# A change to a kernel

A Trainium2 kernel in raw Bass. Each change is traced through the code before it is run; then its result is given, and at the end why.

## The inputs

From the reference program:

~~~python
kernel_name = 'mk_seq_preln_d1_jaxref_r4_9e2440'
~~~

The reference program's inputs, by name, type and shape:

~~~text
L0_attn_x: float32 [2, 1024, 512]
L0_attn_wq: float32 [512, 512]
L0_attn_wk: float32 [512, 128]
L0_attn_wv: float32 [512, 128]
L0_attn_wo: float32 [512, 512]
L0_ffn_gate_W_packed: int32 [4096, 256]
L0_ffn_gate_scales: float32 [4096, 16]
L0_ffn_up_W_packed: int32 [4096, 256]
L0_ffn_up_scales: float32 [4096, 16]
L0_ffn_down_W_packed: int32 [512, 2048]
L0_ffn_down_scales: float32 [512, 128]
~~~

## The kernel

This version passes the check below. Parts that the changes do not touch are left out, as marked.

~~~python
from contextlib import ExitStack
import concourse.bass as bass
import numpy as np
from concourse import mybir
F32 = mybir.dt.float32
F32R = mybir.dt.float32r
BF16 = mybir.dt.bfloat16
FP8 = mybir.dt.float8e5
I32 = mybir.dt.int32
U32 = mybir.dt.uint32
ALU = mybir.AluOpType
ACT = mybir.ActivationFunctionType
AX_X = mybir.AxisListType.X
P = 128
B, T, D = 2, 1024, 512
HEADS, KV_HEADS, HD = 16, 4, 32
REP = HEADS // KV_HEADS
KV = KV_HEADS * HD
MLP, QBLOCK = 4096, 32
TILES = B * T // P
QT_TILES = T // P
DC = D // P
BANK = 512
EPS = 1e-5
MASKED = -1e30
VW = 2 * HD + 1
GELU_C, GELU_A = 0.7978845608028654, 0.044715
GROUP = 2 * P
GROUPS = MLP // GROUP
CHUNKS = B * T // BANK
WORDS = D // 2 * GROUP // P
CODE_SCALE = float(2 ** 14)
class Slots:
    def __init__(self, count, period, first, lag, lead=0):
        self.count, self.period, self.first, self.lag, self.lead = count, period, first, lag, lead
    def run(self, eng, emit):
        loops = (self.count - self.first) // self.period
        for j in range(-self.lead, self.first):
            emit(0, j)
        with eng.Fori(0, loops) as k:
            for j in range(self.first, self.first + self.period):
                emit(k, j)
        for j in range(self.first, self.count + self.lag - loops * self.period):
            emit(loops, j)
    def live(self, k, j):
        return not isinstance(k, int) or 0 <= self.period * k + j < self.count
def wait(eng, sem, value):
    if not isinstance(value, int) or value > 0:
        eng.wait_ge(sem, value)
def block_kernel(nc, x_in, wq_in, wk_in, wv_in, wo_in, rope_in, codes_in, scales_in, out):
    with ExitStack() as ctx:
        def sem(name):
            return ctx.enter_context(nc.semaphore(name))
        def in_scope(scope):
            return lambda name, cols, dt=F32: scope.enter_context(nc.sbuf_tensor(name, [P, cols], dt))
        sb = in_scope(ctx)
# ... lines 57 to 60 left out
        causal = sb("causal", P, BF16)
        causal_t = sb("causal_t", BANK, BF16)
        stats = sb("stats", 2 * 6)
        mean_var = sb("mean_var", 4 * 2)
# ... lines 65 to 67 left out
        xn = [sb(f"xn{r}", D) for r in range(2)]
        lhs_hi = [sb(f"lhs_hi{r}", D, F32R) for r in range(2)]
        lhs_lo = [sb(f"lhs_lo{r}", D, F32R) for r in range(2)]
        neg_part = [sb(f"neg_part{r}", REP * 2) for r in range(2)]
        neg_max = sb("neg_max", REP)
        max_parts = [sb(f"max_parts{r}", REP * 2, F32R) for r in range(4)]
        inv_sum = [sb(f"inv_sum{r}", REP) for r in range(2)]
        with ExitStack() as scope_c:
            sb = in_scope(scope_c)
            q_nat = sb("q_nat", KV_HEADS * TILES * P)
            wo_hi = sb("wo_hi", DC * D, F32R)
            wo_lo = sb("wo_lo", DC * D, F32R)
            attn = [sb(f"attn{r}", D) for r in range(2)]
            with ExitStack() as scope_ab:
                sb = in_scope(scope_ab)
                v_parts = sb("v_parts", KV_HEADS * TILES * VW, F32R)
                k_stack = sb("k_stack", KV_HEADS * TILES * P, F32R)
                with ExitStack() as scope_a:
                    sb = in_scope(scope_a)
                    W = D + 2 * KV
                    w_hi = sb("w_hi", DC * W, F32R)
                    w_lo = sb("w_lo", DC * W, F32R)
                    rope = sb("rope", TILES * 4 * HD)
                    qk_raw = [sb(f"qk_raw{r}", D + KV) for r in range(2)]
                    by_cos = [sb(f"by_cos{r}", D + KV) for r in range(2)]
                    by_sin = [sb(f"by_sin{r}", D + KV) for r in range(2)]
                    k_nat = [sb(f"k_nat{r}", KV) for r in range(2)]
                    k_parts = [sb(f"k_parts{r}", 4 * KV, F32R) for r in range(2)]
                sb = in_scope(scope_ab)
                k_blocks = sb("k_blocks", T, F32R)
                v_blocks = sb("v_blocks", QT_TILES * VW, F32R)
                probs = [sb(f"probs{r}", BANK) for r in range(4)]
                probs_hi = [sb(f"probs_hi{r}", BANK, F32R) for r in range(4)]
                probs_lo = [sb(f"probs_lo{r}", BANK, F32R) for r in range(4)]
                out_t = [sb(f"out_t{r}", BANK) for r in range(2)]
                part_hi = [sb(f"part_hi{r}", P) for r in range(2)]
                part_lo = [sb(f"part_lo{r}", P) for r in range(2)]
                q_parts = [sb(f"q_parts{r}", REP * 4 * HD, F32R) for r in range(4)]
                q_stack = [sb(f"q_stack{r}", REP * P, F32R) for r in range(QT_TILES)]
            with ExitStack() as scope_d:
                sb = in_scope(scope_d)
                xt_hi = sb("xt_hi", DC * B * T, F32R)
                xt_lo = sb("xt_lo", DC * B * T, F32R)
                wg_hi, wg_lo = [None, None], [None, None]
                wg_hi[0] = sb("wg_hi0", 6 * WORDS, F32R)
                wg_lo[0] = sb("wg_lo0", 6 * WORDS, F32R)
                codes = sb("codes", 3 * WORDS, I32)
                scales = sb("scales", 3 * WORDS)
                bits_a = sb("bits_a", WORDS, U32)
                bits_b = sb("bits_b", WORDS, U32)
                w_full = sb("w_full", 2 * WORDS)
        sb = in_scope(ctx)
        wg_hi[1] = sb("wg_hi1", 6 * WORDS, F32R)
        wg_lo[1] = sb("wg_lo1", 6 * WORDS, F32R)
        act_hi = [sb(f"act_hi{r}", BANK, F32R) for r in range(4)]
        act_lo = [sb(f"act_lo{r}", BANK, F32R) for r in range(4)]
        y_buf = [sb(f"y_buf{r}", BANK) for r in range(2)]
        psum = ctx.enter_context(nc.psum_tensor("psum", [P, 8 * BANK], F32))
        def bank(n, cols=BANK, at=0):
            return psum[:, n * BANK + at:n * BANK + at + cols]
        x_in_dma = [sem("x_in_dma0"), sem("x_in_dma1")]
        w_dma, rope_dma, wo_dma = sem("w_dma"), sem("rope_dma"), sem("wo_dma")
# ... lines 130 to 137 left out
        b_by_query, b_part_max, b_max, b_max_hi, b_max_parts, b_mt_ps, b_mt_sb = (sem("b_" + n) for n in (
            "by_query", "part_max", "max", "max_hi", "max_parts", "mt_ps", "mt_sb"))
        b_by_key, b_exp, b_pv = sem("b_by_key"), sem("b_exp"), sem("b_pv")
        b_hi = [sem("b_hi_even"), sem("b_hi_odd")]
        b_lo = [sem("b_lo_even"), sem("b_lo_odd")]
        b_k_dma, b_v_dma = ([sem(f"b_{n}_dma{group}") for group in range(3)] for n in "kv")
        b_out_sb, b_out_ps, b_inv, b_scaled, b_out = (sem("b_" + n) for n in (
            "out_sb", "out_ps", "inv", "scaled", "out"))
# ... lines 146 to 150 left out
        d_gate, d_up, d_square, d_inner, d_tanh, d_gelu, d_y, d_y_hi, d_y_lo, d_down, d_acc = (
            sem("d_" + n) for n in ("gate", "up", "square", "inner", "tanh", "gelu", "y", "y_hi", "y_lo", "down",
                                    "acc"))
        out_dma = sem("out_dma")
        waits_of_pool, waits_of_dve = sem("waits_of_pool"), sem("waits_of_dve")
        passed = {}
        def wait_apart(eng, sem, value):
            wait(eng, sem, value)
            if not isinstance(value, int):
                eng.sem_inc(passed[eng.engine])
        def f32(ap):
            return ap.bitcast(F32)
        def by_g(ap, cols):
            return ap.rearrange("p (g c) -> p g c", g=KV_HEADS, c=cols)
        w_raw = q_nat[:, 0:DC * W]
        wo_raw = [t[:] for t in (*xn, *attn)]
        A = Slots(TILES, period=4, first=6, lag=4)
        def v_part(t, part):
            return by_g(v_parts[:], TILES * VW)[:, :, bass.ds(t * VW + part * HD, HD)]
        def x_tile(t):
            return x_res[:, bass.ds(t * D, D)]
        ORDER = (0, 7, 1, 6, 2, 5, 3, 4)
        PLACE = [ORDER.index(i) for i in range(QT_TILES)]
        FIRST_CHUNK = [sum(i + 1 for i in ORDER[:place]) for place in range(QT_TILES)]
        BLOCK_GROUPS = ((0, 2), (2, 5), (5, 8))
        GROUP_OF = {first: group for group, (first, _) in enumerate(BLOCK_GROUPS)}
        PAIR_CHUNKS = QT_TILES * (QT_TILES + 1) // 2
        UNITS = KV_HEADS * B * QT_TILES
        BS = Slots(KV_HEADS * B * PAIR_CHUNKS, period=PAIR_CHUNKS, first=9, lag=9, lead=27)
        LEAD_PARTS, LEAD_QUERIES, LEAD_BY_QUERY, LEAD_MAXIMA = 27, 21, 15, 5
        def chunk(k, j):
            c = j % PAIR_CHUNKS
            place = max(n for n in range(QT_TILES) if FIRST_CHUNK[n] <= c)
            pair = k + j // PAIR_CHUNKS
            return pair, ORDER[place], c - FIRST_CHUNK[place], QT_TILES * pair + place, PAIR_CHUNKS * k + j
        def unit_at(k, j):
            if not BS.live(k, j):
                return None
            pair, i, kb, u, _ = chunk(k, j)
            return (pair, i, u) if kb == 0 else None
        def units_before(k, j):
            if isinstance(k, int):
                j = min(j, PAIR_CHUNKS * (UNITS // QT_TILES - k))
                if PAIR_CHUNKS * k + j <= 0:
                    return 0
            return chunk(k, j - 1)[3] + 1
        def n_parts(i):
            return -(-(i + 1) * P // BANK)
        def pieces_of(i):
            out = []
            for c in range(n_parts(i)):
                keys = min((i + 1) * P - c * BANK, BANK)
                heads = min(REP, BANK // keys)
                out += [(range(h, h + heads), c, c * BANK, keys) for h in range(0, REP, heads)]
            return out
        PIECES_BEFORE = [sum(len(pieces_of(i)) for i in ORDER[:place]) for place in range(QT_TILES + 1)]
        def wo_part(k, j):
            return j + 8 if isinstance(k, int) and k == 0 and -8 <= j < DC - 8 else None
        def pieces_at(k, j):
            if not BS.live(k, j):
                return None, [], False
            pair, i, kb, u, _ = chunk(k, j)
            p = [(PIECES_BEFORE[-1] * pair + n, n % 2, *rest) for n, rest in enumerate(
                pieces_of(i), PIECES_BEFORE[PLACE[i]])]
            return (pair, i, u), p[len(p) * kb // (i + 1):len(p) * (kb + 1) // (i + 1)], kb == i
        C = Slots(TILES, period=4, first=5, lag=4)
        def first_piece(k, j):
            return {3: 0, 13: 1, 15: 2}.get(C.period * k + j) if isinstance(k, int) else None
        GROUP_ITEMS = CHUNKS * 2
        DS = Slots(GROUPS * GROUP_ITEMS, period=2 * GROUP_ITEMS, first=GROUP_ITEMS, lag=2)
        PIECE_AT = {2: 0, 4: 1, 6: 2}
        def piece(k, j):
            if j % GROUP_ITEMS in PIECE_AT and DS.live(k, j + GROUP_ITEMS):
                m = PIECE_AT[j % GROUP_ITEMS]
                g = j // GROUP_ITEMS + 1
                return m, g % 2, 6 * k + 3 * g + m
            return None
        def columns(buf, m):
            return buf[:, m * 2 * WORDS:(m + 1) * 2 * WORDS]
        CONSTS_A = 15
        def half_count(k, j):
            return PAIR_CHUNKS // 2 * k + j // 2 + 1
        block = ctx.enter_context(nc.Block())
        @block.sync
        def _(sp):
# ... lines 236 to 247 left out
            def load_group(g):
                sp.dma_start(codes[:], codes_in[bass.ds(g, 1), :, :].rearrange("g p w -> (g p) w")
                             ).then_inc(codes_dma, 16)
                sp.dma_start(scales[:], scales_in[bass.ds(g, 1), :, :].rearrange("g s w -> (g s) w").unsqueeze(1)
                             .broadcast_to([P // 16, 16, 3 * WORDS])).then_inc(scales_dma, 16)
            load_group(0)
# ... lines 254 to 256 left out
            for j in range(CHUNKS):
                sp.wait_ge(d_acc, 4 * ((GROUPS - 1) * CHUNKS + j + 1))
                sp.dma_start(out[j * BANK:(j + 1) * BANK, :].rearrange("(n p) d -> p n d", p=P),
                             x_res[:, j * 4 * D:(j + 1) * 4 * D].rearrange("p (n d) -> p n d", n=4)
                             ).then_inc(out_dma, 16)
            sp.wait_ge(out_dma, 16 * CHUNKS)
        @block.gpsimd
        def _(pool):
# ... lines 265 to 270 left out
            for r in range(2):
                first = by_g(k_parts[r][:], P)[:, :, 0:HD]
                pool.memset(f32(first), 0.0).then_inc(consts, 1)
            pool.wait_ge(consts, 7)
            for r in range(2):
                pool.memset(f32(by_g(k_parts[r][:], P)[:, :, 0:2]), 1.0).then_inc(consts, 1)
            v_ones = v_parts[:].rearrange("p (b c) -> p b c", c=VW)[:, :, VW - 1:VW]
            pool.memset(f32(v_ones), 1.0).then_inc(consts, 1)
            for m in (ident[:], ident_bf[:]):
# ... lines 280 to 288 left out
            def inverse_deviation(t, r, mean_sem, veps_sem, rstd_sem):
                wait_apart(pool, mean_sem, t + 1)
                pool.tensor_scalar(var_eps[:, r:r + 1], mean_var[:, 2 * r + 1:2 * r + 2], EPS, None,
                                   ALU.add).then_inc(veps_sem, 1)
                pool.wait_ge(veps_sem, t + 1)
                pool.tensor_tensor(rstd[:, r:r + 1], var_eps[:, r:r + 1], minus_half[:],
                                   ALU.pow).then_inc(rstd_sem, 1)
            def slot_a(k, j):
# ... lines 297 to 299 left out
                if A.live(k, j - 3):
# ... lines 301 to 303 left out
                    cos, sin = (s[r][:].rearrange("p (h a d) -> p h a d", a=2, d=HD // 2) for s in (by_cos, by_sin))
                    q_out = q_nat[:].rearrange("p (g c) -> p g c", g=KV_HEADS)[:, :, bass.ds(t * P, P)]
                    k_out = k_nat[r][:].rearrange("p (h a d) -> p h a d", a=2, d=HD // 2)
                    for a in range(2):
# ... lines 308 to 315 left out
                    wait_apart(pool, a_kt_ps, t - 1)
                    slots = k_parts[r][:].rearrange("p (g s d) -> p g s d", g=KV_HEADS, s=4)
                    k_in = k_nat[r][:].rearrange("p (g d) -> p g d", d=HD)
                    twice = k_nat[r][:].rearrange("p (g d) -> p g d", d=HD).unsqueeze(2).broadcast_to(
                        [P, KV_HEADS, 2, HD])
                    pool.tensor_copy(slots[:, :, 1:3, :], twice).then_inc(a_k_hi, 1)
                    pool.wait_ge(a_k_hi, t + 1)
                    pool.tensor_tensor(slots[:, :, 3, :], k_in, f32(slots[:, :, 1, :]),
                                       ALU.subtract).then_inc(a_k_parts, 1)
            A.run(pool, slot_a)
            pool.wait_ge(a_kt_sb, TILES)
            for r in range(4):
                pool.memset(f32(q_parts[r][:].rearrange("p (h c) -> p h c", h=REP)[:, :, 0:HD]), 0.0).then_inc(consts, 1)
            pool.wait_ge(consts, CONSTS_A + 4)
            def query_parts(pair, i, u):
                wait_apart(pool, b_qt_ps, u - 3)
                slots = q_parts[PLACE[i] % 4][:].rearrange("p (h s d) -> p h s d", h=REP, s=4)
                q_in = q_nat[:, bass.ds((QT_TILES * pair + i) * P, P)].rearrange("p (h d) -> p h d", h=REP)
                pool.tensor_copy(slots[:, :, 1::2, :], q_in.unsqueeze(2).broadcast_to([P, REP, 2, HD])
                                 ).then_inc(b_q_hi, 1)
                wait_apart(pool, b_q_hi, u + 1)
                pool.tensor_tensor(slots[:, :, 2, :], q_in, f32(slots[:, :, 1, :]),
                                   ALU.subtract).then_inc(b_q_parts, 1)
            def load_blocks(pair, dst, src, cols, group, done):
                first, end = BLOCK_GROUPS[group]
                pool.dma_start(dst[:, first * cols:end * cols],
                               src[:, bass.ds((QT_TILES * pair + first) * cols, (end - first) * cols)]
                               ).then_inc(done[group], 16)
            pool.wait_ge(a_rope, TILES)
            for group in range(3):
                load_blocks(0, k_blocks, k_stack, P, group, b_k_dma)
                load_blocks(0, v_blocks, v_parts, VW, group, b_v_dma)
            def reload(k, j, lag, used, dst, src, cols, done):
                if not (BS.live(k, j - lag) and BS.live(k, j - lag + PAIR_CHUNKS)):
                    return
                pair, i, kb, u, n = chunk(k, j - lag)
                for group, (first, end) in enumerate(BLOCK_GROUPS):
                    last_user = [tile for tile in ORDER if tile >= first][-1]
                    if (i, kb) == (last_user, min(last_user, end - 1)):
                        pool.wait_ge(used, n + 1)
                        load_blocks(pair + 1, dst, src, cols, group, done)
            def slot_b(k, j):
                if unit := unit_at(k, j + LEAD_PARTS):
                    query_parts(*unit)
                if BS.live(k, j - 1) and j % 2 == 1:
                    r = (j - 1) % 4
                    n = PAIR_CHUNKS * k + j - 1
                    pool.wait_ge(b_hi[0], half_count(k, j - 1))
                    pool.tensor_tensor(probs_lo[r][:], probs[r][:], f32(probs_hi[r][:]),
                                       ALU.subtract).then_inc(b_lo[0], 1)
                reload(k, j, 1, b_by_key, k_blocks, k_stack, P, b_k_dma)
                reload(k, j, 4, b_pv, v_blocks, v_parts, VW, b_v_dma)
                if BS.live(k, j - 9):
                    pair, i, kb, u, n = chunk(k, j - 9)
                    if kb == i:
                        wait_apart(pool, b_scaled, u + 1)
                        pool.tensor_tensor(q_nat[:, bass.ds((QT_TILES * pair + i) * P, P)], part_hi[PLACE[i] % 2][:], part_lo[PLACE[i] % 2][:],
                                           ALU.add).then_inc(b_out, 1)
            BS.run(pool, slot_b)
            pool.wait_ge(b_out, KV_HEADS * TILES)
            def weights_low(m, buf, n):
                pool.wait_ge(d_w_hi, n + 1)
                pool.tensor_tensor(columns(wg_lo[buf], m), w_full[:], f32(columns(wg_hi[buf], m)),
                                   ALU.subtract).then_inc(d_w_lo, 1)
            def slot_c(k, j):
                t = C.period * k + j
                if C.live(k, j - 2):
                    inverse_deviation(t - 2, j % 2, c_mean, c_veps, c_rstd)
                if (m := first_piece(k, j)) is not None:
                    weights_low(m, 0, m)
            C.run(pool, slot_c)
            def slot_d(k, j):
                s = DS.period * k + j
                if p := piece(k, j):
                    weights_low(*p)
                if DS.live(k, j):
                    pool.wait_ge(d_y_hi, s + 1)
                    pool.tensor_tensor(act_lo[j % 4][:], y_buf[j % 2][:], f32(act_hi[j % 4][:]),
                                       ALU.subtract).then_inc(d_y_lo, 1)
            DS.run(pool, slot_d)
        @block.scalar
        def _(act):
            w3 = w_raw.rearrange("p (c n) -> p c n", c=DC)
            for src, at, n in ((wq_in, 0, D), (wk_in, D, KV), (wv_in, D + KV, KV)):
                act.dma_start(w3[:, :, at:at + n], src.rearrange("(c p) n -> p c n", p=P)).then_inc(w_dma, 16)
            for b in range(B):
                act.dma_start(rope[:].rearrange("p (b n c) -> p b n c", b=B, n=QT_TILES)[:, b],
                              rope_in.rearrange("(n p) c -> p n c", p=P)).then_inc(rope_dma, 16)
            act.wait_ge(w_dma, 48)
            act.activation(w_hi[:], w_raw, ACT.Copy).then_inc(w_hi_done, 1)
            def slot_a(k, j):
                t = A.period * k + j
                if A.live(k, j - 1):
                    r = (j - 1) % 2
                    act.wait_ge(a_xt_ps, t)
                    wait(act, a_qkv_ps, t - 2)
                    act.activation(lhs_hi[r][:], bank(r), ACT.Copy).then_inc(a_xt_hi, 1)
                if A.live(k, j - 4):
                    act.wait_ge(a_kt_ps, t - 3)
                    act.activation(by_g(k_stack[:], B * T)[:, :, bass.ds((t - 4) * P, P)],
                                   by_g(bank(6 + j % 2), P), ACT.Copy).then_inc(a_kt_sb, 1)
                if A.live(k, j - 2):
                    r = j % 2
                    act.wait_ge(a_qkv_ps, t - 1)
                    wait(act, a_rope, t - 3)
                    act.activation(v_part(t - 2, 0),
                                   by_g(bank(3 + 2 * r, KV, KV), HD), ACT.Copy)
                    act.activation(qk_raw[r][:], psum[:, (2 + 2 * r) * BANK:(2 + 2 * r) * BANK + D + KV],
                                   ACT.Copy).then_inc(a_qkv_sb, 1)
            A.run(act, slot_a)
            def queries_out(pair, i, u):
                act.wait_ge(b_qt_ps, u + 1)
                act.activation(q_stack[i][:], bank(5), ACT.Copy).then_inc(b_qt_sb, 1)
            def maxima_out(pair, i, u):
                act.wait_ge(b_mt_ps, u + 1)
                act.activation(q_stack[i][0:2, :], psum[0:2, 5 * BANK:6 * BANK], ACT.Copy).then_inc(b_mt_sb, 1)
            def slot_b(k, j):
                if (c := wo_part(k, j)) is not None:
                    act.wait_ge(wo_dma, 16 * DC)
                    act.activation(wo_hi[:, c * D:(c + 1) * D], wo_raw[c], ACT.Copy).then_inc(wo_hi_done, 1)
                if BS.live(k, j):
                    pair, i, kb, u, n = chunk(k, j)
                    act.wait_ge(b_by_key, n + 1)
                    wait(act, b_pv, n - 3)
                    act.activation(probs[j % 4][:], bank(2 + j % 2), ACT.Exp).then_inc(b_exp, 1)
                    if j % 2 == 0:
                        act.wait_ge(b_exp, n + 1)
                        act.activation(probs_hi[j % 4][:], probs[j % 4][:], ACT.Copy).then_inc(b_hi[0], 1)
                if unit := unit_at(k, j + LEAD_MAXIMA):
                    maxima_out(*unit)
                if unit := unit_at(k, j + LEAD_QUERIES):
                    queries_out(*unit)
                if BS.live(k, j - 4):
                    pair, i, kb, u, n = chunk(k, j - 4)
                    if kb == i:
                        act.wait_ge(b_pv, n + 1)
                        wait(act, b_out_ps, u - 1)
                        act.activation(out_t[PLACE[i] % 2][0:VW, :], bank(4 + 3 * (PLACE[i] % 2))[0:VW, :],
                                       ACT.Copy).then_inc(b_out_sb, 1)
            BS.run(act, slot_b)
            act.wait_ge(b_out, KV_HEADS * TILES)
            def weights_high(m, buf, n):
                act.wait_ge(d_w, n + 1)
                act.activation(columns(wg_hi[buf], m), w_full[:], ACT.Copy).then_inc(d_w_hi, 1)
            def slot_c(k, j):
                t = C.period * k + j
                if C.live(k, j):
                    wait(act, c_at_ps, t - 1)
                    act.activation(by_g(attn[j % 2][:], P), by_g(q_nat[:], TILES * P)[:, :, bass.ds(t * P, P)],
                                   ACT.Copy).then_inc(c_attn, 1)
                if C.live(k, j - 1):
                    r = (j - 1) % 2
                    act.wait_ge(c_at_ps, t)
                    wait(act, c_proj, t - 2)
                    act.activation(lhs_hi[r][:], bank(r), ACT.Copy).then_inc(c_at_hi, 1)
                if C.live(k, j - 4):
                    act.wait_ge(c_xt_ps, t - 3)
                    act.activation(xt_hi[:].rearrange("p (c t) -> p c t", c=DC)[:, :, bass.ds((t - 4) * P, P)],
                                   bank(4 + j % 2).rearrange("p (c t) -> p c t", c=DC),
                                   ACT.Copy).then_inc(c_xt_hi, 1)
                if (m := first_piece(k, j)) is not None:
                    weights_high(m, 0, m)
            C.run(act, slot_c)
            def slot_d(k, j):
# ... lines 480 to 490 left out
                if DS.live(k, j):
                    act.wait_ge(d_y, s + 1)
                    wait(act, d_down, s - 3)
                    act.activation(act_hi[j % 4][:], y[:], ACT.Copy).then_inc(d_y_hi, 1)
            DS.run(act, slot_d)
        @block.vector
        def _(dve):
            passed[dve.engine] = waits_of_dve
            def moments(t, r, r4, stats_sem, mean_sem):
                st = stats[:, 6 * r:6 * r + 6]
                dve.bn_stats(st, x_tile(t)).then_inc(stats_sem, 1)
                wait_apart(dve, stats_sem, t + 1)
                dve.bn_aggr(mean_var[:, 2 * r4:2 * r4 + 2], st).then_inc(mean_sem, 1)
            def normalise(t, r, r4, xn_sem):
                dve.tensor_scalar(xn[r][:], x_tile(t), mean_var[:, 2 * r4:2 * r4 + 1], rstd[:, r4:r4 + 1],
                                  ALU.subtract, ALU.mult).then_inc(xn_sem, 1)
            def slot_a(k, j):
                t = A.period * k + j
                if A.live(k, j):
                    wait_apart(dve, x_in_dma[j // 2 % 2], 16 * (k + j // 4 + 1))
                    moments(t, j % 2, j % 4, a_stats, a_mean)
                if j == 0 and isinstance(k, int) and k == 0:
                    dve.wait_ge(w_hi_done, 1)
                    dve.tensor_tensor(w_lo[:], w_raw, f32(w_hi[:]), ALU.subtract).then_inc(w_lo_done, 1)
# ... lines 515 to 519 left out
                if A.live(k, j - 3):
# ... lines 521 to 524 left out
                    wait(dve, a_rotated, t - 4)
                    for i, (at, n) in enumerate(((0, HEADS), (D, KV_HEADS))):
                        for which, dst in enumerate((by_cos[r], by_sin[r])):
                            table = rope[:, bass.ds((t - 3) * 4 * HD + (2 * i + which) * HD, HD)]
                            last = dve.tensor_tensor(
# ... lines 530 to 533 left out
                if A.live(k, j - 1):
                    r = (j - 1) % 2
                    dve.wait_ge(a_xt_hi, t)
                    dve.tensor_tensor(lhs_lo[r][:], bank(r), f32(lhs_hi[r][:]), ALU.subtract).then_inc(a_xt_lo, 1)
            A.run(dve, slot_a)
            def row_maxima(unit, its_pieces, last):
# ... lines 540 to 546 left out
                if last:
                    dve.wait_ge(b_part_max, its_pieces[-1][0] + 1)
                    each = neg_part[PLACE[i] % 2][:].rearrange("p (h c) -> p h c", h=REP)[:, :, 0:n_parts(i)]
                    dve.tensor_reduce(neg_max[:], each, axis=AX_X, op=ALU.min).then_inc(b_max, 1)
                    dve.wait_ge(b_max, u + 1)
                    wait(dve, b_mt_ps, u - 3)
# ... lines 553 to 557 left out
            def slot_b(k, j):
                if (c := wo_part(k, j)) is not None:
                    part = slice(c * D, (c + 1) * D)
                    dve.wait_ge(wo_hi_done, c + 1)
                    dve.tensor_tensor(wo_lo[:, part], wo_raw[c], f32(wo_hi[:, part]),
                                      ALU.subtract).then_inc(wo_lo_done, 1)
                unit, its_pieces, last = pieces_at(k, j + LEAD_BY_QUERY)
                if unit:
                    row_maxima(unit, its_pieces, last)
                if BS.live(k, j - 1) and j % 2 == 0:
                    r = (j - 1) % 4
                    dve.wait_ge(b_exp, PAIR_CHUNKS * k + j)
                    dve.tensor_copy(probs_hi[r][:], probs[r][:]).then_inc(b_hi[1], 1)
                    dve.wait_ge(b_hi[1], half_count(k, j - 1))
                    dve.tensor_tensor(probs_lo[r][:], probs[r][:], f32(probs_hi[r][:]),
                                      ALU.subtract).then_inc(b_lo[1], 1)
                if BS.live(k, j - 7):
                    pair, i, kb, u, n = chunk(k, j - 7)
                    if kb == i:
                        out3 = bank(6, REP * VW).rearrange("p (h c) -> p h c", h=REP)
                        inv = inv_sum[PLACE[i] % 2]
                        dve.wait_ge(b_out_ps, u + 1)
                        dve.reciprocal(inv[:], out3[:, :, VW - 1]).then_inc(b_inv, 1)
                        dve.wait_ge(b_inv, u + 1)
                        wait(dve, b_out, u - 1)
                        inv3 = inv[:].unsqueeze(2).broadcast_to([P, REP, HD])
                        for dst, at in ((part_hi, 0), (part_lo, HD)):
                            last = dve.tensor_tensor(dst[PLACE[i] % 2][:].rearrange("p (h d) -> p h d", h=REP),
                                                     out3[:, :, at:at + HD], inv3, ALU.mult)
                        last.then_inc(b_scaled, 1)
# ... lines 588 to 612 left out
            def slot_c(k, j):
                t = C.period * k + j
                if C.live(k, j - 1):
                    r = (j - 1) % 2
                    dve.wait_ge(c_at_hi, t)
                    dve.tensor_tensor(lhs_lo[r][:], bank(r), f32(lhs_hi[r][:]), ALU.subtract).then_inc(c_at_lo, 1)
                if C.live(k, j - 3):
                    dve.wait_ge(c_rstd, t - 2)
# ... lines 621 to 636 left out
            def slot_d(k, j):
# ... lines 638 to 645 left out
                if DS.live(k, j):
# ... lines 647 to 650 left out
                    dve.scalar_tensor_tensor(y[:], y[:], 0.5, up, ALU.mult, ALU.mult).then_inc(d_y, 1)
                if j % 2 == 1 and DS.live(k, j - 2):
                    dve.wait_ge(d_down, s - 1)
                    for n in range(4):
                        tile = (j - 2) // 2 % CHUNKS * 4 + n
                        x = x_res[:, tile * D:(tile + 1) * D]
                        dve.tensor_tensor(x, x, bank(4 + n), ALU.add).then_inc(d_acc, 1)
            DS.run(dve, slot_d)
        @block.tensor
        def _(pe):
            pe.wait_ge(consts, CONSTS_A)
            pe.wait_ge(w_lo_done, 1)
            def split_product(dst, lhs, rhs, first=True, last=True, n=DC):
                for c in range(n):
                    for q, (a, b) in enumerate(((0, 0), (0, 1), (1, 0))):
                        mm = pe.matmul(dst, lhs(a, c), rhs(b, c), start=first and c == 0 and q == 0,
                                       stop=last and c == n - 1 and q == 2)
                return mm
            def slot_a(k, j):
                t = A.period * k + j
# ... lines 671 to 677 left out
                if A.live(k, j - 2):
# ... lines 679 to 682 left out
                    wait(pe, a_rope, t - 3)
                    for dst, at, n in ((bank(2 + 2 * r), 0, D), (bank(3 + 2 * r, 2 * KV), D, 2 * KV)):
                        mm = split_product(
                            dst, lambda a, c: (lhs_hi, lhs_lo)[a][r][:, c * P:(c + 1) * P],
                            lambda b, c: (w_hi, w_lo)[b][:, c * W + at:c * W + at + n])
                    mm.then_inc(a_qkv_ps, 1)
                if A.live(k, j - 4):
                    r = j % 2
# ... lines 691 to 697 left out
            def queries(pair, i, u, maxima_before):
                pe.wait_ge(b_q_parts, u + 1)
                wait(pe, b_qt_sb, u)
                wait(pe, b_mt_sb, maxima_before)
                for h in range(REP):
                    tr = pe.transpose(bank(5, P, h * P), f32(q_parts[PLACE[i] % 4][:, h * P:(h + 1) * P]), ident[:])
                tr.then_inc(b_qt_ps, 1)
            def maxima(pair, i, u, queries_before):
                pe.wait_ge(b_max_parts, u + 1)
                wait(pe, b_qt_sb, queries_before)
                wait(pe, b_mt_sb, u)
                for h in range(REP):
                    tr = pe.matmul(psum[0:2, 5 * BANK + h * P:5 * BANK + (h + 1) * P],
                                   max_parts[PLACE[i] % 4][:, 2 * h:2 * h + 2], ident_r[:], start=True, stop=True)
                tr.then_inc(b_mt_ps, 1)
            def scores_by_query(unit, its_pieces):
                pair, i, u = unit
                for n, r, heads, c, at, keys in its_pieces:
                    pe.wait_ge(b_qt_sb, u + 1)
                    wait(pe, b_part_max, n - 1)
                    diagonal = at + keys == (i + 1) * P
                    for place, h in enumerate(heads):
                        mm = pe.matmul(bank(r, keys, place * keys), q_stack[i][:, h * P:(h + 1) * P],
                                       k_stack[:, bass.ds(pair * T + at, keys)], start=True, stop=not diagonal)
                        if diagonal:
                            mm = pe.matmul(bank(r, P, (place + 1) * keys - P), ident_bf[:], causal[:],
                                           start=False, stop=True)
                    mm.then_inc(b_by_query, 1)
            def slot_b(k, j):
                if BS.live(k, j):
                    pair, i, kb, u, n = chunk(k, j)
                    if kb == 0:
                        pe.wait_ge(b_mt_sb, u + 1)
                    if kb in GROUP_OF and PLACE[i] < 2:
                        pe.wait_ge(b_k_dma[GROUP_OF[kb]], 16 * (pair + 1))
                    wait(pe, b_exp, n - 1)
                    mm = pe.matmul(bank(2 + j % 2), k_blocks[:, kb * P:(kb + 1) * P], q_stack[i][:],
                                   start=True, stop=kb != i)
                    if kb == i:
                        mm = pe.matmul(bank(2 + j % 2), ident_bf[:], causal_t[:], start=False, stop=True)
                    mm.then_inc(b_by_key, 1)
                unit, its_pieces, _ = pieces_at(k, j + LEAD_BY_QUERY)
                if unit:
                    scores_by_query(unit, its_pieces)
                if unit := unit_at(k, j + LEAD_MAXIMA):
                    maxima(*unit, units_before(k, j + LEAD_QUERIES))
                if unit := unit_at(k, j + LEAD_QUERIES):
                    queries(*unit, units_before(k, j + LEAD_MAXIMA + 1))
                if BS.live(k, j - 3):
                    pair, i, kb, u, n = chunk(k, j - 3)
                    if kb == 0:
                        wait(pe, b_out_sb, u - 1)
                    if kb in GROUP_OF and PLACE[i] < 2:
                        pe.wait_ge(b_v_dma[GROUP_OF[kb]], 16 * (pair + 1))
                    r = (j - 3) % 4
                    pe.wait_ge(b_lo[r % 2], half_count(k, j - 3))
                    for q, part in enumerate((probs_hi, probs_lo)):
                        mm = pe.matmul(bank(4 + 3 * (PLACE[i] % 2))[0:VW, :], v_blocks[:, kb * VW:(kb + 1) * VW], part[r][:],
                                       start=kb == 0 and q == 0, stop=kb == i and q == 1)
                    mm.then_inc(b_pv, 1)
                if BS.live(k, j - 6):
                    pair, i, kb, u, n = chunk(k, j - 6)
                    if kb == i:
                        pe.wait_ge(b_out_sb, u + 1)
                        wait(pe, b_scaled, u)
                        for h in range(REP):
                            tr = pe.transpose(bank(6, VW, h * VW), out_t[PLACE[i] % 2][0:VW, h * P:(h + 1) * P],
                                              ident[0:VW, 0:VW])
                        tr.then_inc(b_out_ps, 1)
            BS.run(pe, slot_b)
            pe.wait_ge(wo_lo_done, DC)
            pe.wait_ge(b_out, KV_HEADS * TILES)
            def slot_c(k, j):
                t = C.period * k + j
                if C.live(k, j - 1):
                    r = (j - 1) % 2
                    pe.wait_ge(c_attn, t)
                    wait(pe, c_at_lo, t - 2)
                    for c in range(DC):
                        tr = pe.transpose(bank(r, P, c * P), attn[r][:, c * P:(c + 1) * P], ident[:])
                    tr.then_inc(c_at_ps, 1)
                if C.live(k, j - 2):
# ... lines 780 to 782 left out
                    wait(pe, c_x, t - 3)
                    mm = split_product(bank(2 + r), lambda a, c: (lhs_hi, lhs_lo)[a][r][:, c * P:(c + 1) * P],
                                       lambda b, c: (wo_hi, wo_lo)[b][:, c * D:(c + 1) * D])
                    mm.then_inc(c_proj, 1)
                if C.live(k, j - 4):
                    r = j % 2
# ... lines 789 to 797 left out
            def slot_d(k, j):
                s = DS.period * k + j
                if DS.live(k, j):
                    g, chunk, half = j // GROUP_ITEMS, j // 2 % CHUNKS, j % 2
                    wait(pe, d_y, s - 1)
                    for m, done in ((0, d_gate), (1, d_up)):
                        if j % GROUP_ITEMS == 0:
                            pe.wait_ge(d_w_lo, 6 * k + 3 * g + m + 1)
                        split_product(
                            bank(2 * m + j % 2),
                            lambda a, c: columns((wg_hi, wg_lo)[a][g % 2], m)[
                                :, c % 2 * WORDS + c // 2 * GROUP + half * P:
                                c % 2 * WORDS + c // 2 * GROUP + (half + 1) * P],
                            lambda b, c: (xt_hi, xt_lo)[b][:, c * B * T + chunk * BANK:
                                                           c * B * T + (chunk + 1) * BANK]).then_inc(done, 1)
                if DS.live(k, j - 2):
                    i = j - 2
# ... lines 815 to 819 left out
                    for n in range(4):
                        if half == 0:
                            wait(pe, d_acc, 4 * (DS.period // 2 * k + i // 2 - 1) + n + 1)
                        mm = split_product(
                            bank(4 + n), lambda a, c: (act_hi, act_lo)[a][i % 4][:, n * P:(n + 1) * P],
                            lambda b, c: columns((wg_hi, wg_lo)[b][g % 2], 2)[:, half * WORDS:(half + 1) * WORDS],
                            first=half == 0, last=half == 1, n=1)
                    mm.then_inc(d_down, 1)
            DS.run(pe, slot_d)
def rope_tables():
    freqs = (1.0 / np.float32(10000.0) ** (np.arange(0, HD, 2, dtype=np.float32) / np.float32(HD))).astype(np.float32)
    angle = np.arange(T, dtype=np.float32)[:, None] * freqs[None, :]
    cos, sin = np.cos(angle), np.sin(angle)
    q = np.concatenate([cos, cos, sin, -sin], axis=1)
    return np.concatenate([q, q / np.float32(np.sqrt(HD))], axis=1).astype(np.float32)
def kernel(**inputs):
    import concourse.bacc as bacc
    from concourse.bass_utils import run_bass_kernel_spmd
    a = {n.split("_", 1)[1]: np.asarray(v) for n, v in inputs.items()}
    pair, blocks = P, GROUP // QBLOCK
# ... lines 840 to 854 left out
    args = [nc.dram_tensor(f"in_{n}", v.shape, mybir.dt.from_np(v.dtype), kind="ExternalInput").ap()
            for n, v in arrays.items()]
    out = nc.dram_tensor("out", (B * T, D), F32, kind="ExternalOutput").ap()
# ... lines 858 to 861 left out
~~~

## The check

Each version is built for the chip and then run in the instruction-level simulator with its race detector on. The run must end, and the outputs must be finite and agree with the reference within bounds. A version can fail by a data race, a semaphore race, a deadlock, NaN or inf, wrong values, a read of memory that it has not written, or a refusal by the build. The simulator fills memory that was never written with NaN and refuses most reads of bytes that still belong to an earlier tile.

## Change 1, to the kernel above

~~~diff
--- before.py
+++ after.py
@@ -94,8 +94,8 @@
                     k_nat = [sb(f"k_nat{r}", KV) for r in range(2)]
                     k_parts = [sb(f"k_parts{r}", 4 * KV, F32R) for r in range(2)]
                 sb = in_scope(scope_ab)
-                k_blocks = sb("k_blocks", T, F32R)
-                v_blocks = sb("v_blocks", QT_TILES * VW, F32R)
+                k_blocks = sb("k_blocks", (QT_TILES + 2) * P, F32R)
+                v_blocks = sb("v_blocks", (QT_TILES + 2) * VW, F32R)
                 probs = [sb(f"probs{r}", BANK) for r in range(4)]
                 probs_hi = [sb(f"probs_hi{r}", BANK, F32R) for r in range(4)]
                 probs_lo = [sb(f"probs_lo{r}", BANK, F32R) for r in range(4)]
@@ -172,8 +172,9 @@
         ORDER = (0, 7, 1, 6, 2, 5, 3, 4)
         PLACE = [ORDER.index(i) for i in range(QT_TILES)]
         FIRST_CHUNK = [sum(i + 1 for i in ORDER[:place]) for place in range(QT_TILES)]
-        BLOCK_GROUPS = ((0, 2), (2, 5), (5, 8))
-        GROUP_OF = {first: group for group, (first, _) in enumerate(BLOCK_GROUPS)}
+        BLOCK_GROUPS = ((QT_TILES, 0, 2, (7, 1)), (0, 0, 5, (4, 4)), (5, 5, 3, (5, 5)))
+        GROUP_OF = {(0, 0): 0, (7, 2): 1, (7, 5): 2}
+        EARLY_UNITS = (0, 7)
         PAIR_CHUNKS = QT_TILES * (QT_TILES + 1) // 2
         UNITS = KV_HEADS * B * QT_TILES
         BS = Slots(KV_HEADS * B * PAIR_CHUNKS, period=PAIR_CHUNKS, first=9, lag=9, lead=27)
@@ -183,6 +184,9 @@
             place = max(n for n in range(QT_TILES) if FIRST_CHUNK[n] <= c)
             pair = k + j // PAIR_CHUNKS
             return pair, ORDER[place], c - FIRST_CHUNK[place], QT_TILES * pair + place, PAIR_CHUNKS * k + j
+        def block_at(i, kb, cols):
+            place = QT_TILES + kb if i in EARLY_UNITS and kb < 2 else kb
+            return slice(place * cols, (place + 1) * cols)
         def unit_at(k, j):
             if not BS.live(k, j):
                 return None
@@ -337,9 +341,9 @@
                 pool.tensor_tensor(slots[:, :, 2, :], q_in, f32(slots[:, :, 1, :]),
                                    ALU.subtract).then_inc(b_q_parts, 1)
             def load_blocks(pair, dst, src, cols, group, done):
-                first, end = BLOCK_GROUPS[group]
-                pool.dma_start(dst[:, first * cols:end * cols],
-                               src[:, bass.ds((QT_TILES * pair + first) * cols, (end - first) * cols)]
+                place, first, blocks, _ = BLOCK_GROUPS[group]
+                pool.dma_start(dst[:, place * cols:(place + blocks) * cols],
+                               src[:, bass.ds((QT_TILES * pair + first) * cols, blocks * cols)]
                                ).then_inc(done[group], 16)
             pool.wait_ge(a_rope, TILES)
             for group in range(3):
@@ -349,9 +353,8 @@
                 if not (BS.live(k, j - lag) and BS.live(k, j - lag + PAIR_CHUNKS)):
                     return
                 pair, i, kb, u, n = chunk(k, j - lag)
-                for group, (first, end) in enumerate(BLOCK_GROUPS):
-                    last_user = [tile for tile in ORDER if tile >= first][-1]
-                    if (i, kb) == (last_user, min(last_user, end - 1)):
+                for group, (_, _, _, last_user) in enumerate(BLOCK_GROUPS):
+                    if (i, kb) == last_user:
                         pool.wait_ge(used, n + 1)
                         load_blocks(pair + 1, dst, src, cols, group, done)
             def slot_b(k, j):
@@ -438,13 +441,13 @@
                     act.wait_ge(b_by_key, n + 1)
                     wait(act, b_pv, n - 3)
                     act.activation(probs[j % 4][:], bank(2 + j % 2), ACT.Exp).then_inc(b_exp, 1)
-                    if j % 2 == 0:
-                        act.wait_ge(b_exp, n + 1)
-                        act.activation(probs_hi[j % 4][:], probs[j % 4][:], ACT.Copy).then_inc(b_hi[0], 1)
                 if unit := unit_at(k, j + LEAD_MAXIMA):
                     maxima_out(*unit)
                 if unit := unit_at(k, j + LEAD_QUERIES):
                     queries_out(*unit)
+                if BS.live(k, j) and j % 2 == 0:
+                    act.wait_ge(b_exp, PAIR_CHUNKS * k + j + 1)
+                    act.activation(probs_hi[j % 4][:], probs[j % 4][:], ACT.Copy).then_inc(b_hi[0], 1)
                 if BS.live(k, j - 4):
                     pair, i, kb, u, n = chunk(k, j - 4)
                     if kb == i:
@@ -728,10 +731,10 @@
                     pair, i, kb, u, n = chunk(k, j)
                     if kb == 0:
                         pe.wait_ge(b_mt_sb, u + 1)
-                    if kb in GROUP_OF and PLACE[i] < 2:
-                        pe.wait_ge(b_k_dma[GROUP_OF[kb]], 16 * (pair + 1))
+                    if (i, kb) in GROUP_OF:
+                        pe.wait_ge(b_k_dma[GROUP_OF[i, kb]], 16 * (pair + 1))
                     wait(pe, b_exp, n - 1)
-                    mm = pe.matmul(bank(2 + j % 2), k_blocks[:, kb * P:(kb + 1) * P], q_stack[i][:],
+                    mm = pe.matmul(bank(2 + j % 2), k_blocks[:, block_at(i, kb, P)], q_stack[i][:],
                                    start=True, stop=kb != i)
                     if kb == i:
                         mm = pe.matmul(bank(2 + j % 2), ident_bf[:], causal_t[:], start=False, stop=True)
@@ -747,12 +750,12 @@
                     pair, i, kb, u, n = chunk(k, j - 3)
                     if kb == 0:
                         wait(pe, b_out_sb, u - 1)
-                    if kb in GROUP_OF and PLACE[i] < 2:
-                        pe.wait_ge(b_v_dma[GROUP_OF[kb]], 16 * (pair + 1))
+                    if (i, kb) in GROUP_OF:
+                        pe.wait_ge(b_v_dma[GROUP_OF[i, kb]], 16 * (pair + 1))
                     r = (j - 3) % 4
                     pe.wait_ge(b_lo[r % 2], half_count(k, j - 3))
                     for q, part in enumerate((probs_hi, probs_lo)):
-                        mm = pe.matmul(bank(4 + 3 * (PLACE[i] % 2))[0:VW, :], v_blocks[:, kb * VW:(kb + 1) * VW], part[r][:],
+                        mm = pe.matmul(bank(4 + 3 * (PLACE[i] % 2))[0:VW, :], v_blocks[:, block_at(i, kb, VW)], part[r][:],
                                        start=kb == 0 and q == 0, stop=kb == i and q == 1)
                     mm.then_inc(b_pv, 1)
                 if BS.live(k, j - 6):
~~~

### Trace

1. The diff, hunk by hunk.
 - `k_blocks` and `v_blocks` grow from 8 to 10 blocks: 1024 to 1280 and 520 to 650 fp32 columns.
 - `BLOCK_GROUPS` becomes (place, first, blocks, last user). `GROUP_OF` is keyed by (tile, kb). `EARLY_UNITS` is new.
 - `block_at` sends blocks 0 and 1 of tiles 0 and 7 to places 8 and 9.
 - `load_blocks` and `reload` use the new tuples, on `b_k_dma` and `b_v_dma`.
 - ACT: the even `probs_hi` copy moves behind `maxima_out` and `queries_out`.
 - PE: the waits and operands of the by-key and pv matmuls use the new maps.

2. Which place does each chunk read? `ORDER` gives `FIRST_CHUNK` = 0, 1, 9, 11, 18, 21, 27, 31. Tile 0 (chunk 0) reads place 8. Tile 7 (chunks 1 to 8) reads places 8, 9, 2..7. Tile 1 (chunks 9, 10) reads places 0, 1. Group 0 fills 8 and 9 with source blocks 0 and 1, group 1 fills 0..4 and group 2 fills 5..7. The contents match.

3. Are the first reads waited for? Group 0 is awaited at (0,0), chunk 0. Group 1 is awaited at (7,2), chunk 3, its first read. Group 2 is awaited at (7,5), chunk 6. Places 0 and 1 are first read at chunk 9, later on the same PE stream. Each threshold is `16 * (pair + 1)`, one load per pair, so this closes for k and v alike.

4. Are reloads after the last reads? Group 0: last read (7,1), chunk 2. Group 1: (4,4), chunk 35. Group 2: (5,5), chunk 26, with block 6 last read by tile 6 at chunk 17 and block 7 by tile 7. Each reload waits `used >= n + 1`, incremented by the matmul itself. The Trainium skill's TensorE page states that matmuls complete in program order, so earlier reads are finished too. That matmul follows PE's wait on the same group's earlier DMA, so two loads do not share a semaphore in flight. This holds for in-range pairs.

5. Are in-range pairs guaranteed? `BS` has count 288, period 36, first 9, so `loops = 279 // 36 = 7` and k runs 0..6 with j = 9..44. In the prologue, j = 3 gives chunk 2 of pair 0 and loads pair 1, which is fine. Inside the loop with lag 1, chunk 2 occurs at j = 39: `j - lag` = 38, so `pair = k + 1` and the load is for k + 2. At k = 6 that is pair 8, while pairs run 0..7.

6. Does a guard stop it? `live` returns true whenever k is not an int, so both `BS.live` tests pass inside `Fori`. The source is `bass.ds((QT_TILES * 8 + 0) * 128, 256)`, columns 8192..8447 of `k_stack`, whose width is 4*16*128 = 8192. For v, j = 42 gives columns 4160..4289 of `v_parts`, width 4160. Both lie wholly past the tensor. The old last users were chunks 32, 35 and 26, all seen in the loop with pair = k, so the last load was pair 7. The new group 0 therefore adds an out-of-bounds access in the last loop trip. The tail, k = 7, is an int and `live` refuses it there.

7. The ACT move: can it lock? The `probs_hi` copy at slot j now sits behind `maxima_out` of slot j + 5 and `queries_out` of slot j + 21. PE issues those in its own slot j, before pv of chunk j - 3. Their inputs: `b_max_parts` comes from row maxima finished by slot first + i - 15, at most first - 8, before first - 5. `b_q_parts` comes from the Pool at slot first - 27, six slots before PE uses it. Neither needs the even copy of chunk j. PE first needs that copy at slot j + 3 and Pool at j + 1. The threshold `PAIR_CHUNKS * k + j + 1` equals the old `n + 1`. The inner lines of `row_maxima` are partly left out; the printed parts show no cycle.

8. Space. The growth is (256 + 130) * 4 = 1544 bytes per partition, so phase B's total is worth adding.
 - `scope_c`: `q_nat` 32768, `wo_hi` and `wo_lo` 16384, `attn` 4096, together 53248.
 - `scope_ab` in phase B: `v_parts` 16640, `k_stack` 32768, `k_blocks` 5120, `v_blocks` 2600, the three probs families 24576, `out_t` 4096, the part buffers 2048, `q_parts` 8192, `q_stack` 16384, together 112424.
 - Printed outer tensors: `causal` 256, `causal_t` 1024, `stats` 48, `mean_var` 32, `xn` 4096, lhs 8192, `neg_part` 64, `neg_max` 16, `max_parts` 128, `inv_sum` 32, together 13888.
 Sum: 179560.

9. Outer tensors whose declarations are left out but whose size follows from use: `x_res` holds 16 tiles of 512 fp32 columns (it is the DMA source of the F32 `out`), 32768, giving 212328. `ident` is a 128-column fp32 identity, 512; `ident_bf` is 256. That makes 213096, before `ident_r` (possibly 512 more), `var_eps`, `rstd` and `minus_half`.

10. The limit: the Trainium skill's SBUF page gives trn2 224 KiB active minus 16 KiB of DMA-descriptor scratch, about 208 KiB, or 212992 bytes. The new total exceeds this by at least 104 bytes, and by roughly 650 with the small tensors. The earlier version stood at 211552 plus about 550, near 212100, which fits. The scopes nest: `scope_a` is closed before `k_blocks` is allocated, but `v_parts`, `k_stack` and everything in `scope_c` and the outer scope stay live, so no part of the sum is shared. `scope_d` comes after `scope_ab` and is 110592, below the new 112424, so it does not set the peak. The part of `kernel` that builds `nc` is left out, so a different reserve cannot be read off.

11. Weighing. Two faults stand. The phase B allocation passes the 208 KiB budget and would be met first, while the tensors are being allocated. If the reserve were smaller, the pair 8 loads of step 6 would still lie past `k_stack` and `v_parts` for the last loop trip. The forecast is a refusal by the build for lack of SBUF, with an out-of-bounds access next in line.

Verdict before the run: the build refuses it (chance of passing: 5 in 100).

### Result

The version was refused by the build.

~~~text
AssertionError: ran out of SBUF while allocating tensor q_stack7 (dt.float32r[128, 512]); need 2048B, have 1088B (base=228256, top=229344)
  line 861, in kernel: block_kernel(nc, *args, out)
  line 106, in block_kernel: q_stack = [sb(f"q_stack{r}", REP * P, F32R) for r in range(QT_TILES)]
  line 55, in <lambda>: return lambda name, cols, dt=F32: scope.enter_context(nc.sbuf_tensor(name, [P, cols], dt))
~~~

## Trying a fix

Step 10 found the overflow: `q_stack7` needs 2048B and has 1088B, 960 short. The idle `lhs_lo[1]` has its shape and can serve. Step 6's pair 8 load also needs curing: a group 0 trigger at (7, 7), chunk 8, is met in the loop with pair = k.

~~~diff
--- before.py
+++ after.py
@@ -104,5 +104,5 @@
                 part_lo = [sb(f"part_lo{r}", P) for r in range(2)]
                 q_parts = [sb(f"q_parts{r}", REP * 4 * HD, F32R) for r in range(4)]
-                q_stack = [sb(f"q_stack{r}", REP * P, F32R) for r in range(QT_TILES)]
+                q_stack = [sb(f"q_stack{r}", REP * P, F32R) for r in range(QT_TILES - 1)] + [lhs_lo[1]]
             with ExitStack() as scope_d:
                 sb = in_scope(scope_d)
@@ -173,5 +173,5 @@
         PLACE = [ORDER.index(i) for i in range(QT_TILES)]
         FIRST_CHUNK = [sum(i + 1 for i in ORDER[:place]) for place in range(QT_TILES)]
-        BLOCK_GROUPS = ((QT_TILES, 0, 2, (7, 1)), (0, 0, 5, (4, 4)), (5, 5, 3, (5, 5)))
+        BLOCK_GROUPS = ((QT_TILES, 0, 2, (7, 7)), (0, 0, 5, (4, 4)), (5, 5, 3, (5, 5)))
         GROUP_OF = {(0, 0): 0, (7, 2): 1, (7, 5): 2}
         EARLY_UNITS = (0, 7)
~~~

Phase B now ends at 228256, under 229344. ACT first writes the shared buffer after `b_qt_ps`, behind all phase A matmuls; phase C rewrites it behind `c_at_ps`, after every phase B read. Group 0 reloads at slots 9 and 12, so the last in-loop load is pair 7, and the tail's is refused by `live`. The remaining risks are a hidden use of `lhs_lo` in left-out lines and the ordering around the moved ACT copy. Chance of passing: 88 in 100.

The patched version passed the check.

The pass confirms that phase B fits with `lhs_lo[1]` as the eighth `q_stack` buffer; calling it idle there rests partly on left-out lines. The patch cures the fault for the check; it was not run on a chip. The (7, 7) trigger stops the pair 8 load in the printed code, but no run tested that hunk alone. It gives up six chunks of group 0's earlier reload, 8 instead of 2, still well before the old chunk 32.

## Why change 1 failed

Tensors of nested scopes that are open together must all fit below the top; the refusal shows that rule. If the tensors are packed without padding, 584 bytes were free there before the change, less than the 1544 that it adds. A second rule comes from the code: a symbolic k passes `live`, so `live` does not bound the pair inside the loop. The old last users all met the loop with pair = k.

On a chip. The build refuses this version, so no program exists and nothing reaches a chip.

The trace in hindsight. The forecast was right. Steps 8 to 10 decided it, and the byte sum recounts. Step 10's "by roughly 650" is low: the message leaves 960 missing. That estimate rested partly on left-out tensor declarations. Step 10's limit is also at least 32 bytes high: the message's top is 229344, while 224 KiB is 229376.

The second fault of steps 5 and 6 holds in the code, but the failing version was refused before it could run.

To carry over. When a change enlarges buffers in a nested scope that is nearly full, add up every tensor open at that scope's last allocation against the limit. When it moves a prefetch to an earlier chunk of a rolled loop, work out the pair index in the last trip, because a guard such as `live` is true for every symbolic k.
